# A change to a kernel

A Trainium2 kernel in raw Bass for eight cores. Each change is traced through the code before it is run; then its result is given, and at the end why.

## The inputs

The reference program's inputs, by name, type and shape, before any split over the cores:

~~~text
x: float32 [32, 128, 128]
ctx_1024: float32 [32, 120, 128]
itok_BxS2_0_2047: int32 [32, 120]
mask_SxS2_ik1: int32 [128, 120]
mask_1x1xSxS2_ik0: int32 [1, 1, 128, 120]
L0_xattn_Wq: float32 [128, 128]
L0_xattn_bq: float32 [128]
L0_xattn_Wk: float32 [128, 128]
L0_xattn_bk: float32 [128]
L0_xattn_Wv: float32 [128, 128]
L0_xattn_bv: float32 [128]
L0_xattn_Wp: float32 [128, 128]
L0_xattn_bp: float32 [128]
L0_ffn_fast_b: float32 [16, 16]
L0_ffn_w_fc: float32 [512, 128]
L0_ffn_w_proj: float32 [128, 512]
L0_ffn_u: float32 [512, 16]
L0_ffn_v: float32 [16, 128]
L0_ffn_gate: float32 []
L1_xattn_Wq: float32 [128, 128]
L1_xattn_Wk: float32 [128, 128]
L1_xattn_Wv: float32 [128, 128]
L1_ffn_Wg: float32 [128, 8]
L1_ffn_gamma: float32 [8, 128]
L1_ffn_beta: float32 [8, 128]
L1_ffn_W1: float32 [8, 128, 512]
L1_ffn_b1: float32 [8, 512]
L1_ffn_W2: float32 [8, 512, 128]
L1_ffn_b2: float32 [8, 128]
L2_xattn_Wq: float32 [8, 8]
L2_xattn_Wk: float32 [8, 8]
L2_xattn_Wv: float32 [8, 8]
L2_xattn_Wo: float32 [128, 128]
L2_xattn_bo: float32 [128]
L2_ffn_norm_g: float32 [128]
L2_ffn_norm_b: float32 [128]
L2_ffn_slot_g: float32 [128]
L2_ffn_slot_b: float32 [128]
L2_ffn_scale: float32 [1]
L2_ffn_slot_embeds: float32 [16, 64, 128]
L2_ffn_Wg: float32 [16, 128, 256]
L2_ffn_bg: float32 [16, 256]
L2_ffn_Wu: float32 [16, 128, 256]
L2_ffn_bu: float32 [16, 256]
L2_ffn_Wd: float32 [16, 256, 128]
L2_ffn_bd: float32 [16, 128]
L3_xattn_Wq: float32 [128, 128]
L3_xattn_bq: float32 [128]
L3_xattn_Wk: float32 [128, 128]
L3_xattn_bk: float32 [128]
L3_xattn_Wv: float32 [128, 128]
L3_xattn_bv: float32 [128]
L3_xattn_Wo: float32 [128, 128]
L3_xattn_bo: float32 [128]
L3_ffn_scale: float32 [128]
L3_ffn_centroids: float32 [8, 128]
L3_ffn_up_w: float32 [8, 128, 512]
L3_ffn_down_w: float32 [8, 256, 128]
~~~

## The kernel

This version passes the check below. Parts that the changes do not touch are left out, as marked.

~~~python
from contextlib import ExitStack
import numpy as np
import concourse.bass as bass
from concourse import mybir
F32 = mybir.dt.float32
BF16 = mybir.dt.bfloat16
F16 = mybir.dt.float16
I32 = mybir.dt.int32
ALU = mybir.AluOpType
ACT = mybir.ActivationFunctionType
AX = mybir.AxisListType
NCORES = 8
NBATCH, N, D = 32, 128, 128
S2 = 120
NB = NBATCH // NCORES
T = NB * N
H, HD = 16, 8
E1, F1 = 8, 512
E2, SL2, F2 = 16, 64, 256
NS = E2 * SL2
E3, F3 = 8, 256
F0, R0 = 512, 16
# ... lines 23 to 25 left out
BLK = 32
NJ = 128 // BLK
NK = H // NJ
# ... lines 29 to 40 left out
KEEP, N_KEEP = columns(rank=E1, selh=H, sel=E1, v1=D, wg1=E1, gamma=E1, beta=E1, b2=E1, b1=4 * E1, norm_g=1,
                       norm_b=1, slot_g=1, slot_b=1, scale3=1, bd=E2, cent=E3, bgu=4 * E2, bq3=1, bk3=1)
MID, N_MID = columns(fc=F0, pj=F0, q1=D, k1=D, o2=D, slots=NS // 128 * D)
LATE, N_LATE = columns(q3=D, k3=D, v3=D, o3=D)
TINY, N_TINY = columns(fbt=R0, v=D, ut=F0, q8=HD, k8=HD, v8=HD, e8=D)
ROWS = ("L0_xattn_bq", "L0_xattn_bk", "L0_xattn_bv", "L0_xattn_bp", "L2_xattn_bo", "L3_xattn_bv", "L3_xattn_bo")
# ... lines 47 to 51 left out
per("a1", mv=9, rs=3, xn=3 * NB, xn_ps=5, xnt=5, xb=1, kv_ps=2, k=1, vv=1, kexp=1, kn=3, q_ps=1, q=2, exp=1, qk=3,
    kvs_ps=2, qt_ps=1, kvm=1, qt=1, num_ps=2, o=4, ot_ps=2, ot=2, proj_ps=2, x=4, h_ps=4, relu=4, sq=4, dn_ps=2,
    v1_ps=1, v1_sb=1, t_ps=2, t_sb=2, s_ps=2, nm=4, p=2, pt_ps=2, pt=2, pv_ps=2, done=1)
# ... lines 55 to 60 left out
per("m2", xpt=1, lt_ps=8, mx=8, ex=8, rz=8, ed=8, pd_ps=8, pd=8, sl_ps=8, sl_high=8, sl_low=8,
    gu_ps=2 * E2, gelu=2 * E2, ht=2 * E2, high=2 * E2 - LAST2, last=LAST2, low=2 * E2, dn_ps=8, es=8,
    most=7, turn_ps=2, less=3, nmt=2, l_ps=1, even=5, odd=3, bd_ps=3, bd=3, gain=1, ctt=8, cm_ps=2, done=2)
per("m3", xx=1, xpt=3, xlo=1, ds_ps=1, top=7, up_ps=N3, silu=N3, sg=N3, hm=N3, high=N3, low=N3, dn_ps=N3, acc=E3 + 1, stored=2)
RUN = dict(a2=dict(at=0), a3=dict(at=1), m1=dict(mn=0, my=0), m2=dict(mn=1), m3=dict(mn=2, my=1))
CHUNK, PIECE = 2048, 512
# ... lines 67 to 78 stand in the diff
    first = sum(n for step, n in counts.items() if step < (e, c))
    return range(first, first + counts.get((e, c), 0))
def last_pieces():
    return range(pieces(E1, 0).stop, PIECES)
# ... lines 83 to 90 left out
def build(nc, t, out):
    ctx = ExitStack()
    with ctx:
# ... lines 94 to 98 left out
        loaded = semaphores("loaded_", ("x", "ct", "early", "rows", "c", "keep", "mid", "tiny", "mask", "late", "select", "first", "slots",
# ... lines 100 to 102 left out
        def by(name):
            return made[next(engine for engine, names in PREP.items() if name in names)]
        def ready(name, k=1):
            engine, names = next((engine, names) for engine, names in PREP.items() if name in names)
            return made[engine], [n for n, x in enumerate(names, 1) if x == name][k - 1]
# ... lines 108 to 116 left out
        SET = sb("SET", [D, NS])
        WFC = sb("WFC", [D, F0])
        WPJ = sb("WPJ", [128, F0 // 128, D])
        A1 = sb("A1", [D, D])
# ... lines 121 to 133 left out
        def vec(name, k=0, n=1):
            at, _ = KEEP[name]
            return KEP[:, at + k:at + k + n]
        def late(name):
            at, n = LATE[name]
            return LAT[:, at:at + n]
# ... lines 140 to 144 left out
        B1P = sb("B1P", [128, 4 * E1])
        CM2 = sb("CM2", [D, E3])
        CSB = sb("CSB", [128, E3])
        CSQ = sb("CSQ", [D, E3])
        SGB = sb("SGB", [D, 2])
        IDB = sb("IDB", [128, 128], BF16)
        ONE = sb("ONE", [128, 128])
# ... lines 152 to 160 left out
        CT = sb("CT", [D, NB, S2])
# ... lines 162 to 167 left out
        AQT = sb("AQT", [128, NB, D])
# ... lines 169 to 181 left out
        def aa(at, n, *shape):
            return part(AA, at, n, shape)
        QK = aa(0, 1024, 2, NB, D)
        VV = aa(1024, NB * (D + 1), NB, D + 1)
        KVM = aa(1600, NB * 144, NB, 144)
# ... lines 187 to 195 left out
        PTT = aa(3584, 512, NB, N)
        V1 = aa(4096, 512, NB, D)
# ... lines 198 to 201 left out
        MH = sb("MH", [128, NB, D])
        MHT = sb("MHT", [128, NB, D])
# ... lines 204 to 207 left out
        def ma(at, n, *shape):
            return part(MA, at, n, shape)
# ... lines 210 to 280 left out
        RAW = ma(0, N_MID)
        def mid(name):
# ... lines 283 to 289 stand in the diff
            at, n = TINY[name]
            return TIN[0:rows, at:at + n]
        ABS = SET[:, :].rearrange("p (a f) -> p a f", a=2)
        HALF = aa(3584, 1024, 2, F0)
        SCL = [m[:, :, :].rearrange("p b n -> p (b n)") for m in (MH, MHT)]
        FLAT = SMALL[:, :, :, :].rearrange("p a b e -> p (a b e)")
        FBV = FLAT[0:R0, 0:D]
        MKI = FLAT[:, 128:128 + 2 * S2].bitcast(I32).rearrange("p (a b) -> p a b", a=2)
        A8X = FLAT[0:HD, 384:384 + HD]
        BDV = aa(3280, 128)
        SE = mid("slots").rearrange("p (k d) -> p k d", k=8)
# ... lines 301 to 304 left out
        PS = ctx.enter_context(nc.psum_tensor("PS", [128, 8, 512], F32))
        def bank(k, lo=0, hi=512, rows=128):
            return PS[0:rows, k, lo:hi]
        def half4(k):
            return PS[:, k, 0:2 * N].rearrange("p (b n) -> p b n", b=2)
        def bank4(k, n=128, rows=128):
            return PS[0:rows, k, 0:4 * n].rearrange("p (b n) -> p b n", b=4)
# ... lines 312 to 316 left out
        def _(pool):
# ... lines 318 to 346 left out
            pool.tensor_tensor(KHL["a2"][:, 1, :], CT[:, :, :].rearrange("p b n -> p (b n)"), KHL["a2"][:, 0, :],
                               ALU.subtract).then_inc(by("k2l"), 1)
# ... lines 349 to 366 left out
            half, scale = HALF[:, 1, :], SCL[1]
            pool.wait_ge(*ready("compared"))
            step(pool.tensor_tensor(half, ABS[:, 1, :], half, ALU.subtract))
            pool.tensor_tensor(WPJ[:, :, :].rearrange("p c d -> p (c d)"), half, scale, ALU.mult).then_inc(by("wpj"), 1)
            pool.wait_ge(loaded["w1"], 16)
            def gain(k):
                for e in range(E1 // 2 * k, E1 // 2 * k + E1 // 2):
                    last = pool.tensor_scalar(W1G[:, e % (E1 // 2), :], W1[:, e, :], vec("gamma", e), WS, ALU.mult, ALU.mult)
                last.then_inc(by("w1g"), 1)
            gain(0)
            rstd(a1, "a1", 2)
            pool.wait_ge(*ready("slot_mv"))
            pool.tensor_tensor(SRS, SRS, EXPO[:, :], ALU.pow).then_inc(by("slot_rs"), 1)
            pool.wait_ge(*ready("slot_rs"))
            for k in range(8):
                last = pool.tensor_scalar(SE[:, k, :], SE[:, k, :], SMV[:, k, 0:1], SRS[:, k:k + 1], ALU.subtract, ALU.mult)
            last.then_inc(by("slot_xn"), 1)
            def attention(stage, bias):
# ... lines 385 to 387 left out
                pool.tensor_tensor(X[:, :, :], X[:, :, :], BC[:, bias, :].unsqueeze(1).to_broadcast([128, NB, D]),
# ... lines 389 to 393 left out
                    pool.tensor_tensor(ETL[u % 3][0:S2], ET[u % 2][0:S2], ETH[u % 3][0:S2], ALU.subtract).then_inc(sem["at_etl"], 1)
# ... lines 395 to 404 stand in the diff
                        pool.tensor_tensor(X[:, :, :], X[:, :, :], AN[:, :, :], ALU.add).then_inc(sem["m1_xx"], 1)
            def m2():
                v = turn("m2")
                def after(name, k=1):
                    pool.wait_ge(sem["m2_" + name], v("m2_" + name, k))
                def share(k):
                    after("rz", k + 1)
                    pool.tensor_tensor(ED[k % 5][:, :, :], ED[k % 5][:, :, :], RZ2[:, k, :].unsqueeze(2).to_broadcast([128, NB, N]),
# ... lines 413 to 449 left out
        def _(act):
            def copy(dst, src, name):
                act.activation(dst, src, ACT.Copy).then_inc(sem[name], 1)
            def wait(name, k=1):
                act.wait_ge(sem["a1_" + name], k)
            act.dma_start(CT[:, :, :], t["ct"]).then_inc(loaded["ct"], 16)
            act.wait_ge(loaded["ct"], 16)
            act.activation(KHL["a2"][:, 0, :], CT[:, :, :].rearrange("p b n -> p (b n)"), ACT.Copy).then_inc(by("k2h"), 1)
            wait("xn_ps", 1)
            copy(ANT[:, :, :], bank4(1), "a1_xnt")
            kq = QK[0:S2, 1, :, :]
            wait("k")
            act.activation(kq, kq, ACT.Exp).then_inc(sem["a1_kexp"], 1)
            wait("q", 2)
            act.activation(QK[:, 0, :, :], QK[:, 0, :, :], ACT.Exp).then_inc(sem["a1_exp"], 1)
            act.wait_ge(*ready("ones"))
            wait("kv_ps", 2)
            copy(VV[0:S2, :, 0:D], bank4(0, 128, S2), "a1_vv")
# ... lines 468 to 479 stand in the diff
                wait("ot_ps", h + 1)
                copy(ANT[:, 2 * h:2 * h + 2, :], half4((2, 6)[h]), "a1_ot")
            act.wait_ge(*ready("scales_pj"))
# ... lines 483 to 496 stand in the diff
                    wait("sq", c - 1)
                act.activation(R1[:, c % 2, :], bank((1, 2, 3, 0)[c]), ACT.Relu).then_inc(sem["a1_relu"], 1)
            def keys(stage, k):
                made = f"ke{stage[1]}"
                act.wait_ge(*ready(made + "_ps", k + 1))
                act.activation(KE[stage][:, k, :], bank(KEY_BANKS[stage][k], 0, NB * S2), ACT.Copy).then_inc(by(made), 1)
            def high(k):
                act.wait_ge(*ready("betar_ps"))
# ... lines 505 to 520 stand in the diff
                    last = act.activation(SS[:, b, :], SS[:, b, :], ACT.Exp, bias=NM1[:, b:b + 1], accum_out=SM1[:, b:b + 1])
                last.then_inc(sem["a1_p"], 1)
            for h in range(2):
# ... lines 524 to 534 stand in the diff
                def after(name, k=1):
                    act.wait_ge(sem["at_" + name], v("at_" + name, k))
                for h in range(2):
                    after("xn_ps", h + 1)
                    copy(ANT[:, 2 * h:2 * h + 2, :], half4((0, 6)[h]), "at_xnt")
                for h in range(2):
                    after("q_ps", h + 1)
                    act.activation(QHL[:, 0, 2 * N * h:2 * N * h + 2 * N], bank((1, 7)[h], 0, 2 * N), ACT.Identity,
                                   bias=0.0 if stage == "a2" else vec("bq3")).then_inc(sem["at_qh"], 1)
# ... lines 544 to 561 left out
                for u in range(UNITS):
# ... lines 563 to 566 left out
                    act.activation(ET[u % 2][0:S2].rearrange("p (a h) n -> p a (h n)", a=2), src, ACT.Exp,
                                   scale=float(HD) ** -0.5).then_inc(sem["at_exp"], 1)
# ... lines 569 to 572 left out
                    act.activation(ETH[u % 3][0:S2].rearrange("p (a h) n -> p a (h n)", a=2), src, ACT.Exp,
                                   scale=float(HD) ** -0.5).then_inc(sem["at_exp"], 1)
# ... lines 575 to 579 left out
                copy(ANT[:, 3, :], bank(4, 0, N), "at_ot")
            def m1():
                v = turn("m1")
                for s in range(M1N):
                    if s == 4:
                        act.wait_ge(sem["mn_xh_ps"], v("mn_xh_ps", 1))
# ... lines 586 to 592 stand in the diff
                            act.wait_ge(sem["m1_up_ps"], v("m1_up_ps", 4 * e + c + 1))
                            if e:
# ... lines 595 to 603 stand in the diff
                            chunk = p // (CHUNK // PIECE)
                            act.wait_ge(loaded[f"bounce{chunk % 2}"], 16 * (chunk // 2 + 1))
                            src, high_half, _ = piece(p)
                            act.activation(high_half, src, ACT.Copy, scale=WS).then_inc(by("wh"), 1)
# ... lines 608 to 614 left out
            def m2():
                v = turn("m2")
                def after(name, k=1):
                    act.wait_ge(sem["m2_" + name], v("m2_" + name, k))
                def dispatch(k):
# ... lines 620 to 622 left out
                    for b in range(NB):
                        last = act.activation(ED[k % 5][:, b, :], bank(LOGITS[k % 4], 128 * b, 128 * b + 128), ACT.Exp,
                                              bias=NM2[:, k, b:b + 1], accum_out=ZZ2[:, k, b:b + 1])
# ... lines 626 to 631 left out
                def slot_high(k):
                    after("sl_ps", k + 1)
                    act.activation(SLS[:, 2 * k:2 * k + 2, 0, :], bank(SLOTS[k % 2]).rearrange("p (a n) -> p a n", a=2), ACT.Identity,
                                   bias=vec("norm_b")).then_inc(sem["m2_sl_high"], 1)
                def gelu(n):
# ... lines 637 to 642 left out
                    act.activation(GL[e % 2][:, j, :], bank(GU[e % 2][j], 0, 256), ACT.Gelu, scale=1.0 / WS,
                                   bias=vec("bgu", n)).then_inc(sem["m2_gelu"], 1)
# ... lines 645 to 716 left out
        def _(dve):
# ... lines 718 to 750 left out
                dve.scalar_tensor_tensor(low_half, src, WS, high_half, ALU.mult, ALU.subtract).then_inc(by("wl"), 1)
            def a1():
                v = turn("a1")
                x = X
                def after(name, k=1):
                    dve.wait_ge(sem["a1_" + name], k)
# ... lines 757 to 765 left out
                dve.tensor_tensor(heads, raw, high.unsqueeze(2).to_broadcast([S2, 64, HD]), ALU.subtract).then_inc(sem["a1_k"], 1)
# ... lines 767 to 780 left out
                after("kn", 2)
# ... lines 782 to 791 stand in the diff
                    ps = bank((1, 3)[h]).rearrange("p (b n) -> p b n", b=2)
                    dve.tensor_tensor(KVM[:, 2 * h:2 * h + 2, 0:D], ps[:, :, 0:D],
                                      early("bd").unsqueeze(1).to_broadcast([128, 2, D]), ALU.mult)
# ... lines 795 to 800 stand in the diff
                    return dve.scalar_tensor_tensor(HALF[:, a, :], w, -1.0, HALF[:, a, :], ALU.mult, ALU.is_gt)
                dve.wait_ge(*ready("half"))
                dve.wait_ge(loaded["mid"], 16)
                step(compare(0))
                for h in range(2):
                    after("num_ps", h + 1)
                    ps = bank((0, 1)[h]).rearrange("p (b n) -> p b n", b=2)
                    dve.reciprocal(DIN[:, 2 * h:2 * h + 2, :], ps[:, :, D:D + H]).then_inc(sem["a1_o"], 1)
# ... lines 809 to 816 left out
                half = HALF[:, 0, :]
                step(dve.tensor_tensor(ABS[:, 0, :], ABS[:, 0, :], half, ALU.subtract))
                step(dve.tensor_tensor(ABS[:, 0, :], ABS[:, 0, :], SCL[0], ALU.mult))
                dve.wait_ge(*ready("low_ps"))
                dve.wait_ge(loaded["rows"], 16)
                dve.scalar_tensor_tensor(WFC[:, :], bank(7), GATE, ABS[:, 0, :], ALU.mult, ALU.add).then_inc(by("wfc"), 1)
# ... lines 823 to 826 left out
                for b in range(NB):
                    after("x", b // 2 + 1)
# ... lines 829 to 835 stand in the diff
                norm(v, "a1", 1, x)
                dve.wait_ge(*ready("half_pj"))
                compare(1).then_inc(by("compared"), 1)
                dve.wait_ge(loaded["keep"], 16)
                dve.tensor_scalar(BUS[:, :], vec("bgu", 2 * E2, 2 * E2), WS, None, ALU.mult)
                dve.tensor_scalar(CM2[:, :], vec("cent", 0, E3), -2.0, None, ALU.mult)
                dve.tensor_tensor(CSQ[:, :], vec("cent", 0, E3), vec("cent", 0, E3), ALU.mult).then_inc(by("cents"), 1)
# ... lines 843 to 846 left out
                dve.wait_ge(loaded["slots"], 16)
                for k in range(4):
                    dve.bn_stats(SST[:, k, :], SE[:, k, :])
                for h in range(2):
# ... lines 851 to 855 left out
                    if h == 0:
                        for k in range(4, 8):
                            other = dve.bn_stats(SST[:, k, :], SE[:, k, :])
                        other.then_inc(by("slot_stats"), 1)
                last.then_inc(sem["a1_mv"], 1)
                stats(v, "a1", 2, x, begun=True)
                dve.wait_ge(*ready("slot_stats"))
                for k in range(8):
                    last = dve.bn_aggr(SMV[:, k, :], SST[:, k, :])
                last.then_inc(by("slot_aggr"), 1)
                dve.wait_ge(*ready("slot_aggr"))
                dve.tensor_scalar(SRS, SMV[:, :, 1], LN_EPS, None, ALU.add).then_inc(by("slot_mv"), 1)
                norm(v, "a1", 2, x)
                dve.wait_ge(loaded["mask"], 32)
                dve.tensor_copy(IDB[:, :], IDN)
                dve.tensor_reduce(NEGL[:, :], IDN.rearrange("p (g a h) -> p a g h", g=4, a=2)[:, 1, :, :], AX.XY, ALU.max, negate=True)
                for g in range(NJ):
                    last = dve.tensor_copy(SELH[BLK * g:BLK * g + BLK, :], vec("selh", 0, H)[0:2 * H])
                last.then_inc(by("consts"), 1)
# ... lines 875 to 883 stand in the diff
                    after("s_ps", h + 1)
                    dve.tensor_tensor(SS[:, own, :], PS[:, (3, 1)[h], 0:2 * S2].rearrange("p (b n) -> p b n", b=2),
                                      MB1[:, :].unsqueeze(1).to_broadcast([128, 2, S2]), ALU.add).then_inc(sem["a1_nm"], 1)
                    after("nm", 2 * h + 1)
                    dve.tensor_reduce(NM1[:, own], SS[:, own, :], AX.X, ALU.max, negate=True).then_inc(sem["a1_nm"], 1)
# ... lines 889 to 894 stand in the diff
                for b in range(NB):
# ... lines 896 to 902 left out
                def after(name, k=1):
                    dve.wait_ge(sem["at_" + name], v("at_" + name, k))
# ... lines 905 to 985 left out
                def after(name, k=1):
                    dve.wait_ge(sem["m1_" + name], v("m1_" + name, k))
# ... lines 988 to 1050 left out
            def m2():
                v = turn("m2")
                x = X
                def after(name, k=1):
                    dve.wait_ge(sem["m2_" + name], v("m2_" + name, k))
# ... lines 1056 to 1084 left out
                def rows(k):
# ... lines 1086 to 1149 left out
                def after(name, k=1):
                    dve.wait_ge(sem["m3_" + name], v("m3_" + name, k))
# ... lines 1152 to 1209 left out
        def _(pe):
            mm = pe.matmul
            def flip(k, src, rows=128, cols=128, n=4):
                for b in range(n):
                    last = pe.transpose(PS[0:cols, k, rows * b:rows * b + rows], src[0:rows, b, :], IDN[0:rows, 0:rows])
                return last
# ... lines 1216 to 1220 left out
            def warm_up(k, n):
                table = EAR[:, 0:512].bitcast(BF16).rearrange("p (n a) -> p a n", a=2)[:, 1, :]
                for _ in range(n):
                    mm(bank(k), table[:, 0:128], table, start=True, stop=True)
            def warm(k, n):
                for _ in range(n):
                    mm(bank(k), SELX[:, SEL_QH, 0, :], SELX[:, SEL_QH, :, :], start=True, stop=True)
# ... lines 1228 to 1231 left out
            def a1():
                def after(name, k=1):
                    pe.wait_ge(sem["a1_" + name], k)
                def inc(ins, name):
                    ins.then_inc(sem["a1_" + name], 1)
                def beta_rows(r):
                    for g in range(4):
                        last = mm(bank(5)[BLK * g:BLK * g + BLK, :], BETAS[:, r, BLK * g:BLK * g + BLK], W1[:, 4 * r + g, :],
                                  start=(r == 0), stop=(r == 1))
                    return last
                def beta_columns():
# ... lines 1243 to 1249 stand in the diff
                    dst = bank(KEY_BANKS[stage][k], 0, NB * S2)
                    mm(dst, SELX[:, SEL_KH, k, :], KHL[stage][:, 0, :], start=True, stop=False)
                    mm(dst, SELX[:, SEL_KL, k, :], KHL[stage][:, 1, :], start=False, stop=True).then_inc(by(f"ke{stage[1]}_ps"), 1)
                def warm_ones(n):
                    table = ONE[:, :].bitcast(BF16)
# ... lines 1255 to 1267 stand in the diff
                    last = mm(bank(3, 128 * b, 128 * b + 128, S2), CT[:, b, :], early("wk0"), start=False, stop=(b == NB - 1))
                inc(last, "kv_ps")
                inc(turned(1, AN, "a1_xn", 1), "xn_ps")
                warm_ones(2)
# ... lines 1272 to 1274 left out
                inc(last, "q_ps")
                for b in range(NB):
                    last = mm(bank(0, 128 * b, 128 * b + 128, S2), CT[:, b, :], early("wv0"), start=False, stop=(b == NB - 1))
                inc(last, "kv_ps")
                pe.wait_ge(loaded["tiny"], 16)
                e8 = tiny("e8", HD)
                mm(bank(6, 0, D, R0), tiny("fbt"), tiny("v"), start=True, stop=True)
# ... lines 1282 to 1298 stand in the diff
                    for b in range(2):
# ... lines 1300 to 1322 stand in the diff
                        last = mm(half4((2, 6)[h])[:, b % 2, :], OO[:, b, :], IDN, start=False, stop=(b % 2 == 1))
                    inc(last, "ot_ps")
                for h in range(2):
                    after("ot", h + 1)
# ... lines 1327 to 1343 stand in the diff
                        last = pe.transpose(half4((0, 3)[h])[:, b % 2, :], AN[:, b, :], IDN)
                    inc(last, "xn_ps")
# ... lines 1346 to 1354 stand in the diff
                        after("sq", max(c, h) + 1)
                        for b in (2 * h, 2 * h + 1):
# ... lines 1357 to 1372 stand in the diff
                        last = pe.transpose(half4((0, 3)[h])[:, b % 2, :], AN[:, b, :], IDN)
                    inc(last, "xn_ps")
                for h in range(2):
                    after("xnt", h + 4)
                    mm(bank((1, 0)[h], 0, 2 * N), A1[:, :], ANT[:, 2 * h:2 * h + 2, :], start=True, stop=True).then_inc(sem["a1_t_ps"], 1)
                for h in range(2):
                    after("t_sb", h + 1)
# ... lines 1380 to 1386 stand in the diff
                        last = pe.transpose(bank((0, 3)[h], N * (b % 2), N * (b % 2) + N, S2), SS[:, b, :], IDN)
                    inc(last, "pt_ps")
                after("v1_sb")
                for h in range(2):
                    after("pt", h + 1)
# ... lines 1392 to 1397 stand in the diff
                last.then_inc(by("v3_ps"), 1)
                for k in range(NK):
                    pe.wait_ge(*(ready("ke2", 3 + k) if k < 2 else ready("ke3", k - 1)))
# ... lines 1401 to 1408 stand in the diff
                    pe.wait_ge(sem["at_" + name], v("at_" + name, k))
                if stage == "a2":
                    pe.wait_ge(*ready("masks"))
                    pe.wait_ge(*ready("consts"))
                    pe.wait_ge(*ready("ke2", NK))
                    pe.wait_ge(*ready("va2", 2))
                    pe.wait_ge(*ready("bda"))
                else:
                    pe.wait_ge(*ready("ke3", NK))
                    pe.wait_ge(*ready("va3", 2))
# ... lines 1419 to 1445 left out
                def scores(b, r):
# ... lines 1447 to 1456 left out
                    for k in range(NK):
                        for i, j in enumerate(js):
                            rows = slice(BLK * j, BLK * j + BLK)
# ... lines 1460 to 1463 left out
                def turned_scores(u):
# ... lines 1465 to 1474 left out
                    for k in range(NK):
                        for a, dst in enumerate(banks):
                            rows = slice(BLK * (2 * r + a), BLK * (2 * r + a) + BLK)
                            mm(bank(dst, N * k, N * k + N, S2), ke[rows, k, S2 * b:S2 * b + S2], QE[rows, k, N * b:N * b + N],
                               start=(stage == "a3" and k == 0), stop=False)
                def less_maxima(u):
# ... lines 1481 to 1484 left out
                    for k in range(NK):
                        for a, dst in enumerate(banks):
                            j = 2 * r + a
                            rows = slice(BLK * j, BLK * j + BLK)
# ... lines 1489 to 1544 left out
            def m1():
                v = turn("m1")
                def after(name, k=1):
                    pe.wait_ge(sem["m1_" + name], v("m1_" + name, k))
                for s in range(M1N):
                    if s == 5:
                        pe.wait_ge(loaded["w2"], 16)
                    if s == 0:
                        pe.wait_ge(*ready("consts", 1))
                    if s == 11:
                        pe.wait_ge(*ready("w1l", 1))
                        pe.wait_ge(*ready("b1p", 1))
                        pe.wait_ge(*ready("v3", 1))
                    if s == 11 + 4 * E1 // 4:
                        pe.wait_ge(*ready("w1l", 2))
# ... lines 1560 to 1569 stand in the diff
                        after("xht", 2)
# ... lines 1571 to 1573 left out
                    if s >= 11:
                        e, c = divmod(s - 11, 4)
                        if e < E1:
# ... lines 1577 to 1585 left out
                            if n == 0:
# ... lines 1587 to 1592 stand in the diff
                            for b in range(NB):
# ... lines 1594 to 1610 left out
                def after(name, k=1):
                    pe.wait_ge(sem["m2_" + name], v("m2_" + name, k))
# ... lines 1613 to 1720 left out
            def m3():
                v = turn("m3")
                def after(name, k=1):
                    pe.wait_ge(sem["m3_" + name], v("m3_" + name, k))
# ... lines 1725 to 1740 left out
                def down(n):
# ... lines 1742 to 1747 left out
                    for b in range(cols.start // N, cols.stop // N):
                        dst = downs(e, b)
                        h, l = (HMS[m % 4][:, i, N * b:N * b + N] for i in range(2))
                        half = e == E3 - 1 and b >= NB // 2
# ... lines 1752 to 1808 left out
def kernel(**inputs):
# ... lines 1810 to 1820 left out
    def select(*thirds):
# ... lines 1822 to 1829 left out
    every = dict(
        early=pack(EARLY, 128, wk0=g["L0_xattn_Wk"].T, wv0=g["L0_xattn_Wv"].T, wq0=g["L0_xattn_Wq"].T, wp0=g["L0_xattn_Wp"].T,
                   idn=eye, bd=(head[:, None] == head[None, :]).astype(np.float32)),
        keep=pack(KEEP, 128, rank=np.tile(np.arange(E1, 0, -1, dtype=np.float32), (128, 1)),
# ... lines 1834 to 1840 left out
        mid=pack(MID, 128, fc=g["L0_ffn_w_fc"].T, pj=g["L0_ffn_w_proj"].T.reshape(4, 128, D).transpose(1, 0, 2),
                 q1=g["L1_xattn_Wq"], k1=g["L1_xattn_Wk"], o2=g["L2_xattn_Wo"].T,
                 slots=g["L2_ffn_slot_embeds"].reshape(NS // 128, 128, D).transpose(1, 0, 2)),
        late=pack(LATE, 128, q3=g["L3_xattn_Wq"], k3=g["L3_xattn_Wk"], v3=g["L3_xattn_Wv"], o3=g["L3_xattn_Wo"]),
        tiny=pack(TINY, R0, fbt=g["L0_ffn_fast_b"].T, v=g["L0_ffn_v"], ut=g["L0_ffn_u"].T, q8=g["L2_xattn_Wq"],
                  k8=g["L2_xattn_Wk"], v8=g["L2_xattn_Wv"], e8=(np.arange(HD)[:, None] == dim[None, :]).astype(np.float32)),
        rows=np.concatenate([g[name].reshape(-1) for name in ROWS] + [g["L0_ffn_gate"].reshape(1), g["L2_ffn_scale"].reshape(1)])[None],
        select=np.stack([select(0, 1), select(2), select(0, 2), select(1)], axis=1),
        mask1=g["mask_SxS2_ik1"], mask2=g["mask_1x1xSxS2_ik0"].reshape(N, S2),
        w1=g["L1_ffn_W1"].transpose(1, 0, 2), w2=g["L1_ffn_W2"].reshape(E1, F1 // 128, 128, D).transpose(2, 0, 1, 3),
# ... lines 1851 to 1869 left out
~~~

## The check

Each version is built for the chip and then run in the instruction-level simulator with its race detector on. The run must end, and the outputs must be finite and agree with the reference within bounds. A version can fail by a data race, a semaphore race, a deadlock, NaN or inf, wrong values, a read of memory that it has not written, or a refusal by the build. The simulator fills memory that was never written with NaN and refuses most reads of bytes that still belong to an earlier tile.

## Change 1, to the kernel above

~~~diff
--- before.py
+++ after.py
@@ -67,12 +67,12 @@
 SPLIT = 3 * E2 * F2 + 2 * E3 * F3 + E3 * F3
 PIECES = SPLIT // PIECE
 PREP = dict(
-    pool=("one", "ones", "k2l", "betas", "va2", "va2", "wpj", "w1g", "slot_rs", "slot_xn", "va3", "va3", "w1g"),
-    scalar=("k2h", "fbv", "a8x", "abs", "a1w", "half", "half_pj", "o2", "betar", "k3h", "w1h", "ke2", "ke2", "ke2", "ke2", "ke3", "ke3", "ke3", "ke3", "set", "set",
+    pool=("one", "ones", "k2l", "betas", "va2", "va2", "wpj", "w1g", "slot_rs", "slot_xn", "w1g", "va3", "va3"),
+    scalar=("k2h", "fbv", "a8x", "a1w", "abs", "half", "half_pj", "o2", "betar", "w1h", "k3h", "ke2", "ke2", "ke2", "ke2", "ke3", "ke3", "ke3", "ke3", "set", "set",
             "w1h") + ("wh",) * PIECES,
-    vector=("scales", "bdv", "wfc", "scales_pj", "bda", "compared", "cents", "slot_stats", "slot_aggr", "slot_mv", "consts", "masks",
-            "sgb", "b1p", "k3l", "w1l", "v3", "w1l", "w1l") + ("wl",) * PIECES,
-    tensor=("tiny_ps", "a1w_ps", "sums_ps", "low_ps", "bda_ps", "o2_ps", "betar_ps", "ke2_ps", "k3_ps", "beta_ps", "ke2_ps", "ke2_ps", "ke2_ps",
+    vector=("bdv", "scales", "wfc", "scales_pj", "bda", "compared", "cents", "slot_stats", "slot_aggr", "slot_mv", "consts", "masks",
+            "sgb", "k3l", "b1p", "w1l", "v3", "w1l", "w1l") + ("wl",) * PIECES,
+    tensor=("tiny_ps", "a1w_ps", "low_ps", "sums_ps", "sums_pj_ps", "betar_ps", "bda_ps", "o2_ps", "k3_ps", "beta_ps", "ke2_ps", "ke2_ps", "ke2_ps", "ke2_ps",
             "v3_ps", "ke3_ps", "ke3_ps", "ke3_ps", "ke3_ps", "set_ps", "set_ps"))
 def pieces(e, c):
     counts = {(i, j): 2 if j == 2 else 1 for i in range(1, E1) for j in range(4) if (1, 0) < (i, j) < (E1 - 1, 2)}
@@ -283,7 +283,7 @@
             at, n = MID[name]
             return RAW[:, at:at + n]
         W1G = ma(2432, 2048, E1 // 2, F1)
-        V32 = ma(4480, NB * D, NB, D)
+        V32 = aa(0, NB * D, NB, D)
         KHL = {stage: ma(4992 + 480 * i, NB * S2).bitcast(F16).rearrange("p (a n) -> p a n", a=2) for i, stage in enumerate(KE)}
         TIN = ma(6400, N_TINY)
         def tiny(name, rows=R0):
@@ -395,10 +395,10 @@
             def m1():
                 v = turn("m1")
                 rstd(v, "mn")
+                pool.wait_ge(*ready("w1l", 2))
+                gain(1)
                 pool.wait_ge(*ready("v3"))
                 split("a3", V32[0:S2])
-                pool.wait_ge(*ready("w1l", 2))
-                gain(1)
                 for s in range(M1N):
                     if s == 3:
                         pool.wait_ge(sem["my_xn"], v("my_xn", NB))
@@ -468,12 +468,12 @@
             act.wait_ge(*ready("tiny_ps"))
             act.activation(FBV, bank(6, 0, D, R0), ACT.Copy).then_inc(by("fbv"), 1)
             act.activation(A8X, bank(6, 128, 128 + HD, HD), ACT.Copy).then_inc(by("a8x"), 1)
-            act.wait_ge(loaded["mid"], 16)
-            act.activation(ABS.rearrange("p a f -> p (a f)"), RAW[:, 0:2 * F0], ACT.Abs).then_inc(by("abs"), 1)
             wait("qt_ps")
             copy(AQT[:, :, :], bank4(2), "a1_qt")
             act.wait_ge(*ready("a1w_ps"))
-            act.activation(A1[:, :], bank(7, 0, 128), ACT.Copy).then_inc(by("a1w"), 1)
+            act.activation(A1[:, :], bank(5, 0, 128), ACT.Copy).then_inc(by("a1w"), 1)
+            act.wait_ge(loaded["mid"], 16)
+            act.activation(ABS.rearrange("p a f -> p (a f)"), RAW[:, 0:2 * F0], ACT.Abs).then_inc(by("abs"), 1)
             act.wait_ge(*ready("scales"))
             act.activation(HALF[:, 0, :], SCL[0], ACT.Copy, scale=0.5).then_inc(by("half"), 1)
             for h in range(2):
@@ -483,14 +483,11 @@
             act.activation(HALF[:, 1, :], SCL[1], ACT.Copy, scale=0.5).then_inc(by("half_pj"), 1)
             act.wait_ge(*ready("o2_ps"))
             act.activation(W2O[:, :], bank(7, 384, 512), ACT.Copy).then_inc(by("o2"), 1)
-            act.wait_ge(*ready("betar_ps"))
-            act.activation(AQT[:, :, :].rearrange("p b n -> p (b n)"), bank(5), ACT.Copy).then_inc(by("betar"), 1)
             for h in range(2):
                 wait("xn_ps", h + 2)
                 copy(ANT[:, 2 * h:2 * h + 2, :], half4((0, 3)[h]), "a1_xnt")
-            act.wait_ge(loaded["keep"], 16)
-            act.wait_ge(*ready("k3_ps"))
-            act.activation(KHL["a3"][:, 0, :], bank(7, 0, NB * S2), ACT.Identity, bias=vec("bk3")).then_inc(by("k3h"), 1)
+            act.wait_ge(*ready("betar_ps"))
+            act.activation(PTT[:, :, :].rearrange("p b n -> p (b n)"), bank(5), ACT.Copy).then_inc(by("betar"), 1)
             for c in range(4):
                 wait("h_ps", c + 1)
                 if c >= 2:
@@ -505,16 +502,17 @@
                 act.wait_ge(*ready("w1g", k + 1))
                 act.activation(W1S[:, E1 // 2 * k:E1 // 2 * k + E1 // 2, 0:F1], W1G, ACT.Copy).then_inc(by("w1h"), 1)
             high(0)
-            for k in range(NK):
-                keys("a2", k)
-            wait("v1_ps")
-            copy(V1[0:S2, :, :], bank4(2, D, S2), "a1_v1_sb")
             for h in range(2):
                 wait("xn_ps", h + 4)
                 copy(ANT[:, 2 * h:2 * h + 2, :], half4((0, 3)[h]), "a1_xnt")
             for h in range(2):
                 wait("t_ps", h + 1)
                 act.activation(AQT[:, 2 * h:2 * h + 2, :], half4((1, 0)[h]), ACT.Copy, scale=float(D) ** -0.5).then_inc(sem["a1_t_sb"], 1)
+            wait("v1_ps")
+            copy(V1[0:S2, :, :], bank4(2, D, S2), "a1_v1_sb")
+            act.wait_ge(loaded["keep"], 16)
+            act.wait_ge(*ready("k3_ps"))
+            act.activation(KHL["a3"][:, 0, :], bank(7, 0, NB * S2), ACT.Identity, bias=vec("bk3")).then_inc(by("k3h"), 1)
             for h in range(2):
                 wait("nm", 2 * h + 2)
                 for b in (2 * h, 2 * h + 1):
@@ -524,11 +522,13 @@
                 wait("pt_ps", h + 1)
                 copy(PTT[0:S2, 2 * h:2 * h + 2, :], PS[0:S2, (0, 3)[h], 0:2 * N].rearrange("p (b n) -> p b n", b=2), "a1_pt")
             for k in range(NK):
+                keys("a2", k)
+            for k in range(NK):
                 keys("a3", k)
-            act.wait_ge(*ready("sgb"))
-            for k in range(2):
+            def set_half(k):
+                act.wait_ge(*ready("sgb"))
                 act.wait_ge(*ready("set_ps", k + 1))
-                act.activation(SET[:, 512 * k:512 * k + 512], bank((6, 0)[k]), ACT.Identity, bias=SGB[:, 1:2],
+                act.activation(SET[:, 512 * k:512 * k + 512], bank(3 + k), ACT.Identity, bias=SGB[:, 1:2],
                                scale=SGB[:, 0:1]).then_inc(by("set"), 1)
             def attention(stage):
                 v = turn(stage)
@@ -586,7 +586,6 @@
                         copy(MHT[:, :, :].rearrange("p b n -> p (b n)").bitcast(F16)[:, 0:T], bank(1), "m1_xht")
                     if s == 11:
                         act.wait_ge(*ready("b1p", 1))
-                        act.wait_ge(*ready("va3", 2))
                     if s >= 11:
                         e, c = divmod(s - 11, 4)
                         if e < E1:
@@ -595,9 +594,11 @@
                                 act.wait_ge(sem["m1_dn_ps"], v("m1_dn_ps", 4 * (e - 1) + c + 1))
                             act.activation(HID[:, c, :], bank(5 + (4 * e + c) % 3), ACT.Relu, scale=1.0 / WS,
                                            bias=B1P[:, 4 * e + c:4 * e + c + 1]).then_inc(sem["m1_ring"], 1)
-                        if (e, c) == (0, 1):
+                        if (e, c) == (0, 0):
                             act.wait_ge(sem["m1_xn_ps"], v("m1_xn_ps", 1))
                             copy(ANT[:, :, :], bank4(0), "m1_xht")
+                        if e == 0 and 1 <= c <= 2:
+                            set_half(c - 1)
                         if (e, c) == (1, 1):
                             high(1)
                         for p in last_pieces() if (e, c) == (E1, 0) else pieces(e, c):
@@ -782,10 +783,8 @@
                 dve.tensor_tensor(heads, heads, inverse.unsqueeze(2).to_broadcast([S2, 64, HD]), ALU.mult).then_inc(sem["a1_kn"], 1)
                 after("qk", 1)
                 dve.reciprocal(QKR[:, 0:64], QKS[:, 0:64]).then_inc(sem["a1_qk"], 1)
-                dve.wait_ge(*ready("sums_ps"))
-                dve.tensor_scalar(SCL[0], bank(4), 1.0 / D, 1e-5, ALU.mult, ALU.max).then_inc(by("scales"), 1)
                 dve.wait_ge(loaded["early"], 16)
-                dve.wait_ge(*ready("tiny_ps"))
+                dve.wait_ge(*ready("a8x"))
                 dve.tensor_tensor(BDV, bank(6, 256, 384), early("bd"), ALU.mult).then_inc(by("bdv"), 1)
                 for h in range(2):
                     after("kvs_ps", h + 1)
@@ -795,6 +794,8 @@
                     last = dve.tensor_tensor(KVM[:, 2 * h:2 * h + 2, D:D + H], ps[:, :, D:D + 1].to_broadcast([128, 2, H]),
                                              BD[:, :, 0].unsqueeze(1).to_broadcast([128, 2, H]), ALU.mult)
                 last.then_inc(sem["a1_kvm"], 1)
+                dve.wait_ge(*ready("sums_ps"))
+                dve.tensor_scalar(SCL[0], bank(4), 1.0 / D, 1e-5, ALU.mult, ALU.max).then_inc(by("scales"), 1)
                 def compare(a):
                     w = RAW[:, F0 * a:F0 * a + F0]
                     dve.tensor_tensor(ABS[:, a, :], w, HALF[:, a, :], ALU.is_gt)
@@ -829,7 +830,8 @@
                     last = dve.bn_stats(AST[:, b, :], x[:, b, :])
                 last.then_inc(sem["a1_mv"], 1)
                 stats(v, "a1", 1, x, begun=True)
-                dve.tensor_scalar(SCL[1].rearrange("p (c d) -> p c d", c=4), bank(5, 0, 128).unsqueeze(1).to_broadcast([128, 4, D]),
+                dve.wait_ge(*ready("sums_pj_ps"))
+                dve.tensor_scalar(SCL[1].rearrange("p (c d) -> p c d", c=4), bank(0, 0, 128).unsqueeze(1).to_broadcast([128, 4, D]),
                                   1.0 / F0, 1e-5, ALU.mult, ALU.max).then_inc(by("scales_pj"), 1)
                 dve.wait_ge(*ready("bda_ps"))
                 dve.tensor_tensor(BDA[:, :], bank(4, 0, D), early("bd"), ALU.mult).then_inc(by("bda"), 1)
@@ -875,9 +877,6 @@
                 dve.tensor_scalar(MB1[:, :], MKI[:, 0, :], 0.0, -BIG, ALU.is_equal, ALU.mult)
                 dve.tensor_scalar(MB2[:, :], MKI[:, 1, :], 0.0, -1e20, ALU.is_equal, ALU.mult).then_inc(by("masks"), 1)
                 dve.tensor_scalar(SGB[:, :], vec("slot_g", 0, 2), SCALE2, None, ALU.mult).then_inc(by("sgb"), 1)
-                dve.wait_ge(*ready("beta_ps"))
-                dve.tensor_tensor(B1P[:, :], bank(6, 136, 136 + 4 * E1), vec("b1", 0, 4 * E1), ALU.add)
-                dve.tensor_copy(CSB[:, :], bank(6, 168, 168 + E3)).then_inc(by("b1p"), 1)
                 dve.wait_ge(*ready("masks"))
                 for h in range(2):
                     own = slice(2 * h, 2 * h + 2)
@@ -889,6 +888,9 @@
                 dve.wait_ge(*ready("k3h"))
                 dve.scalar_tensor_tensor(KHL["a3"][:, 1, :], bank(7, 0, NB * S2), vec("bk3"), KHL["a3"][:, 0, :], ALU.add,
                                          ALU.subtract).then_inc(by("k3l"), 1)
+                dve.wait_ge(*ready("beta_ps"))
+                dve.tensor_tensor(B1P[:, :], bank(6, 136, 136 + 4 * E1), vec("b1", 0, 4 * E1), ALU.add)
+                dve.tensor_copy(CSB[:, :], bank(6, 168, 168 + E3)).then_inc(by("b1p"), 1)
                 low(0)
                 after("p", 2)
                 step(dve.reciprocal(RM1[:, :], SM1[:, :]))
@@ -1243,7 +1245,7 @@
                     rows = IDN.rearrange("p (g r) -> p r g", g=4)[:, 0:2, :]
                     b1 = bank(6, 136, 136 + 4 * E1).rearrange("p (r g c) -> p r g c", r=2, g=4)
                     for c in range(4):
-                        mm(b1[:, :, :, c], AQT[:, c, :], rows, start=True, stop=True)
+                        mm(b1[:, :, :, c], PTT[:, c, :], rows, start=True, stop=True)
                     pe.wait_ge(*ready("cents"))
                     mm(bank(6, 168, 168 + E3), ONE[:, :], CSQ[:, :], start=True, stop=True).then_inc(by("beta_ps"), 1)
                 def keys(stage, k):
@@ -1255,13 +1257,12 @@
                     for _ in range(n):
                         mm(bank(7, 0, 256), table[:, 0:128], table, start=True, stop=True)
                 pe.wait_ge(*ready("one"))
-                warm_ones(16)
+                warm_ones(14)
                 pe.wait_ge(loaded["first"], 16)
                 for k, row, n in ((3, BK0, S2), (0, BV0, S2), (2, BQ0, N)):
-                    warm_ones(3)
                     mm(bank(k, 0, T, n), ONE[0:1, 0:n], FIRST[:, D * row:D * row + D].unsqueeze(1).to_broadcast([1, NB, D]),
                        start=True, stop=False)
-                warm_ones(8)
+                warm_ones(2)
                 pe.wait_ge(loaded["ct"], 16)
                 pe.wait_ge(loaded["early"], 16)
                 for b in range(NB):
@@ -1282,17 +1283,13 @@
                 mm(bank(6, 128, 128 + HD, HD), tiny("q8", HD), tiny("k8", HD), start=True, stop=True)
                 mm(bank(6, 256, 384), e8, tiny("v8", HD).unsqueeze(1).to_broadcast([HD, H, HD]), start=True,
                    stop=True).then_inc(by("tiny_ps"), 1)
-                warm_ones(6)
+                warm_ones(3)
                 after("exp")
                 inc(flip(2, QK[:, 0]), "qt_ps")
                 pe.wait_ge(loaded["mid"], 16)
-                mm(bank(7, 0, 128), mid("q1"), mid("k1"), start=True, stop=True).then_inc(by("a1w_ps"), 1)
-                pe.wait_ge(*ready("ones"))
-                pe.wait_ge(*ready("abs"))
-                mm(bank(4), ONE[:, :], ABS[:, 0, :], start=True, stop=True)
-                for c in range(4):
-                    last = mm(bank(5, 0, D), ONE[:, :], ABS[:, 1, D * c:D * c + D], start=(c == 0), stop=(c == 3))
-                last.then_inc(by("sums_ps"), 1)
+                mm(bank(5, 0, 128), mid("q1"), mid("k1"), start=True, stop=True).then_inc(by("a1w_ps"), 1)
+                pe.wait_ge(*ready("fbv"))
+                mm(bank(7), FBV, tiny("ut"), start=True, stop=True).then_inc(by("low_ps"), 1)
                 after("kn", 3)
                 after("vv")
                 for h in range(2):
@@ -1300,23 +1297,19 @@
                         last = mm(bank((1, 3)[h], 256 * b, 256 * b + D + 1), QK[0:S2, 1, 2 * h + b, :],
                                   VV[0:S2, 2 * h + b, :], start=True, stop=True)
                     inc(last, "kvs_ps")
-                pe.wait_ge(*ready("a1w"))
-                pe.wait_ge(*ready("fbv"))
-                mm(bank(7), FBV, tiny("ut"), start=True, stop=True).then_inc(by("low_ps"), 1)
-                pe.wait_ge(*ready("a8x"))
-                pe.wait_ge(*ready("half"))
-                mm(bank(4, 0, D), e8, A8X.unsqueeze(1).to_broadcast([HD, H, HD]), start=True, stop=True).then_inc(by("bda_ps"), 1)
+                pe.wait_ge(*ready("abs"))
+                mm(bank(4), ONE[:, :], ABS[:, 0, :], start=True, stop=True).then_inc(by("sums_ps"), 1)
                 after("qt")
+                after("kvm")
+                for h in range(2):
+                    for b in range(2):
+                        last = mm(bank((0, 1)[h], 256 * b, 256 * b + D + H), AQT[:, 2 * h + b, :], KVM[:, 2 * h + b, :],
+                                  start=True, stop=True)
+                    inc(last, "num_ps")
                 after("qk", 3)
                 pe.wait_ge(*ready("bdv"))
                 for b in range(NB):
                     mm(half4((2, 6)[b // 2])[:, b % 2, :], QK[:, 0, b, :], IDN, start=(b % 2 == 0), stop=False)
-                after("kvm")
-                for h in range(2):
-                    for b in range(2):
-                        last = mm(bank((0, 1)[h], 256 * b, 256 * b + D + H), AQT[:, 2 * h + b, :], KVM[:, 2 * h + b, :],
-                                  start=True, stop=True)
-                    inc(last, "num_ps")
                 for h in range(2):
                     after("o", h + 3)
                     for b in (2 * h, 2 * h + 1):
@@ -1327,17 +1320,19 @@
                     for b in (2 * h, 2 * h + 1):
                         last = mm(half4((3, 2)[h])[:, b % 2, :], ANT[:, b, :], early("wp0"), start=True, stop=True)
                     inc(last, "proj_ps")
+                for c in range(4):
+                    last = mm(bank(0, 0, D), ONE[:, :], ABS[:, 1, D * c:D * c + D], start=(c == 0), stop=(c == 3))
+                last.then_inc(by("sums_pj_ps"), 1)
+                pe.wait_ge(*ready("betas"))
+                pe.wait_ge(loaded["w1"], 16)
+                pe.wait_ge(*ready("a1w"))
+                beta_rows(0)
+                beta_rows(1).then_inc(by("betar_ps"), 1)
+                pe.wait_ge(*ready("a8x"))
+                pe.wait_ge(*ready("half"))
+                mm(bank(4, 0, D), e8, A8X.unsqueeze(1).to_broadcast([HD, H, HD]), start=True, stop=True).then_inc(by("bda_ps"), 1)
                 pe.wait_ge(*ready("wfc"))
                 mm(bank(7, 384, 512), BDV, mid("o2"), start=True, stop=True).then_inc(by("o2_ps"), 1)
-                pe.wait_ge(*ready("betas"))
-                pe.wait_ge(loaded["w1"], 16)
-                pe.wait_ge(*ready("scales_pj"))
-                beta_rows(0)
-                beta_rows(1).then_inc(by("betar_ps"), 1)
-                pe.wait_ge(loaded["select"], 16)
-                pe.wait_ge(*ready("k2l"))
-                pe.wait_ge(*ready("bda"))
-                keys("a2", 0)
                 for h in range(2):
                     for b in (2 * h, 2 * h + 1):
                         after("xn", NB + b + 1)
@@ -1346,9 +1341,6 @@
                 after("xnt", 3)
                 for c in range(4):
                     inc(mm(bank((1, 2, 3, 0)[c]), WFC[:, 128 * c:128 * c + 128], ANT[:, :, :], start=True, stop=True), "h_ps")
-                pe.wait_ge(loaded["late"], 16)
-                pe.wait_ge(*ready("o2"))
-                mm(bank(7, 0, NB * S2), late("k3"), CT[:, :, :], start=True, stop=True).then_inc(by("k3_ps"), 1)
                 pe.wait_ge(*ready("wpj"))
                 for h in range(2):
                     for c in range(4):
@@ -1357,16 +1349,13 @@
                             last = mm(half4(1 + h)[:, b % 2, :], R2[:, c, 128 * b:128 * b + 128], WPJ[:, c, :],
                                       start=(c == 0 and b % 2 == 0), stop=(c == 3 and b % 2 == 1))
                     inc(last, "dn_ps")
-                pe.wait_ge(*ready("betar"))
-                beta_columns()
-                keys("a2", 1)
-                for k in (2, 3):
-                    pe.wait_ge(*ready("ke2", k - 1))
-                    keys("a2", k)
                 after("x", 4)
                 for b in range(NB):
                     last = mm(bank(2, 128 * b, 128 * b + 128, S2), CT[:, b, :], vec("v1", 0, D), start=True, stop=True)
                 inc(last, "v1_ps")
+                pe.wait_ge(loaded["late"], 16)
+                pe.wait_ge(*ready("o2"))
+                mm(bank(7, 0, NB * S2), late("k3"), CT[:, :, :], start=True, stop=True).then_inc(by("k3_ps"), 1)
                 for h in range(2):
                     for b in (2 * h, 2 * h + 1):
                         after("xn", 2 * NB + b + 1)
@@ -1380,7 +1369,14 @@
                     for b in (2 * h, 2 * h + 1):
                         last = mm(bank((3, 1)[h], S2 * (b % 2), S2 * (b % 2) + S2), AQT[:, b, :], CT[:, b, :], start=True, stop=True)
                     inc(last, "s_ps")
-                warm_up(0, 5)
+                pe.wait_ge(*ready("betar"))
+                pe.wait_ge(*ready("o2"))
+                beta_columns()
+                pe.wait_ge(loaded["select"], 16)
+                pe.wait_ge(*ready("k2l"))
+                pe.wait_ge(*ready("bda"))
+                keys("a2", 0)
+                keys("a2", 1)
                 for h in range(2):
                     after("p", h + 1)
                     for b in (2 * h, 2 * h + 1):
@@ -1392,6 +1388,9 @@
                     for b in (2 * h, 2 * h + 1):
                         last = mm(half4(1 + h)[:, b % 2, :], PTT[0:S2, b, :], V1[0:S2, b, :], start=True, stop=True)
                     inc(last, "pv_ps")
+                for k in (2, 3):
+                    pe.wait_ge(*ready("ke2", k - 1))
+                    keys("a2", k)
                 pe.wait_ge(*ready("k3l"))
                 for b in range(NB):
                     last = mm(bank(7, 128 * b, 128 * b + 128, S2), CT[:, b, :], late("v3"), start=True, stop=True)
@@ -1401,8 +1400,9 @@
                     keys("a3", k)
                 pe.wait_ge(*ready("slot_xn"))
                 pe.wait_ge(*ready("b1p"))
-                flip(6, SE[:, 0:4, :]).then_inc(by("set_ps"), 1)
-                flip(0, SE[:, 4:8, :]).then_inc(by("set_ps"), 1)
+                flip(3, SE[:, 0:4, :]).then_inc(by("set_ps"), 1)
+                pe.wait_ge(*ready("ke3", 3))
+                flip(4, SE[:, 4:8, :]).then_inc(by("set_ps"), 1)
             def attention(stage):
                 v = turn(stage)
                 def after(name, k=1):
@@ -1560,10 +1560,9 @@
                     if s == 11 + 4 * E1 // 2:
                         pe.wait_ge(*ready("w1l", 3))
                     if s == 3:
-                        pe.wait_ge(*ready("set", 2))
-                        warm(5, 6)
                         turned(1, MH, "mn_xh", v("mn_xh", 1)).then_inc(sem["mn_xh_ps"], 1)
-                        warm(5, 4)
+                        pe.wait_ge(*ready("ke3", NK))
+                        warm(5, 3)
                     if s == 11 + 1:
                         turned(0, AN, "my_xn", v("my_xn", 1)).then_inc(sem["m1_xn_ps"], 1)
                     if s == 11 + 3:
@@ -1587,6 +1586,8 @@
                                 after("xlo")
                             mm(bank(5 + n % 3), high, flat[:, T:2 * T], start=False, stop=True).then_inc(sem["m1_up_ps"], 1)
                         if 1 <= e <= E1:
+                            if c == 0 and e == 1:
+                                pe.wait_ge(*ready("set", 2))
                             if c == 0 and e >= 3:
                                 after("acc", e - 2 + (e > 4))
                             after("ring", 4 * (e - 1) + c + 1)
~~~

### Trace

1. The hunks in order.
- PREP: reorders names and adds `sums_pj_ps`.
- `V32` moves from `ma(4480…)` to `aa(0,512)`.
- Pool m1: `gain(1)` now precedes `split("a3")`.
- Act: `a1w` reads bank 5 and precedes `abs`; `betar` goes to PTT and sits after the `xnt` copies; `k3h`, V1 and the a2 keys are later; `set_half` reads banks 3 and 4 inside m1; the `va3` wait is dropped; the ANT copy is one trip earlier.
- Vector: `bdv` waits on `a8x`; `scales` follows KVM; `scales_pj` reads bank 0; `b1p` follows `k3l`.
- PE: fewer warm-ups; `a1w` to bank 5; low, sums, num, sums_pj, betar, k3, beta columns and keys move; set flips go to banks 3 and 4; the waits in m1 change.

2. Does each `ready` index still match the order of issue?
- Scalar code: k2h, fbv, a8x, a1w, abs, half, half_pj, o2, betar, w1h, k3h, ke2×4, ke3×4, set at (0,1) and (0,2), w1h at (1,1), then wh. `pieces` begins after (1,0), and `high(1)` stands before the pieces of (1,1). The tuple agrees.
- Vector: bdv, scales, wfc, scales_pj, bda, …, sgb, k3l, b1p, w1l. The printed part agrees.
- Tensor: tiny, a1w, low, sums, sums_pj, betar, bda, o2, k3, beta, ke2×4, v3, ke3×4, set×2. Agrees.
- Pool: `gain(1)` gives w1g before the two va3. Agrees.

3. Bank 5. `a1w_ps` is written there, Act copies it, and `beta_rows` follows `pe.wait_ge(*ready("a1w"))`. The reader of betar is Act, and PE waits `ready("betar")` before `beta_columns` and the a2 keys. Bank 7 no longer holds a1w, so `low_ps` needs only `fbv` and its own queue order after the warm-ups. `o2_ps` waits wfc, k3 waits o2, and v3 waits k3l.

4. Bank 4: sums, then `bda_ps` behind `ready("half")`. Act makes half only after `scales`, which is the read of bank 4. Keys wait `bda`.

5. Bank 0 for sums_pj. The last earlier readers are the vector num operations; PE has waited `after("o", 4)`. The next writer is the transpose for `xn_ps`, behind `after("xn", NB + b + 1)`. Vector issues `norm(v, "a1", 1, x)` after the `scales_pj` read, and the Trainium skill (TensorE page) calls that queue strict FIFO. Closed. ABS[:,1] is overwritten by `compare(1)` only after half_pj, which follows scales_pj and so sums_pj.

6. Was the dropped `ready("ones")` protecting ONE? The first warm-ups use ONE after `ready("one")`, and Act waits `ones` before filling VV, so PE's `after("vv")` carries it to the kvs matmuls.

7. PTT now carries betar: `aa(3584, 512)` is the same bytes as HALF[:,0]. Vector last reads that half in the ABS subtraction before wfc. Act issues betar after its `o2_ps` wait; PE gave o2_ps only after `ready("wfc")`. So the write follows the read. Then `pt` overwrites PTT: PE issues `beta_columns` ahead of `pt_ps`, and matmuls complete in program order on PE, so Act's `wait("pt_ps")` covers it. SS coexisted with PTT before. Where R1 and R2 lie is left out; they are written between betar and its use. Only an overlap with 3584–4095 would hurt, and no printed line shows one.

8. Which wait went with the moved `beta_columns()`? It holds `ready("cents")`, formerly PE's route to `loaded["keep"]` before `vec("v1", 0, D)` is read in v1_ps. Is KEEP now unordered? PE still does `after("x", 4)`. Vector waits keep before `cents`, before the loop around dn; the last two x increments depend on dn_ps. The increment lines are left out, but `after("x", b // 2 + 1)` shows that the first two belong to the projection, and the rest are awaited before v1 after dn. The order holds if vector makes them, which the surrounding `dve` loop indicates. Act waits keep itself before `vec("bk3")`.

9. Key banks. The table is left out. Waits `ke2` k−1 for k = 2, 3 and `ke3` k−1 imply two alternating banks; betar's wait guards 5, bda's guards 4. On that reading `ready("ke3", 3)` frees bank 4 for `flip(4, …)`, and `ready("ke3", NK)` frees bank 5 before `warm(5, 3)`. Bank 3 was read by the pt copy, and PE waited `pt` 2 earlier.

10. Deadlock around the late a2 keys. PE issues keys 0 and 1 without waiting for ke2, then transposes SS, waits pt, does pv, and waits ke2 1. Act does nm, p, pt, and then keys; pt needs only pt_ps. No cycle. Vector does nm, k3h, k3l, beta_ps, low(0): Act makes k3h after v1_sb, and PE issues k3 before s_ps. The beta columns need betar, o2 and cents, all earlier. Closed.

11. Early chain: PE sums waits abs; Act abs follows qt and a1w, whose PE parts are issued earlier. Vector KVM precedes its `sums_ps` wait, so num gets KVM. No cycle. BDV's wait on a8x implies tiny_ps and removes an overlap of two readers of bank 6.

12. In m1, Act at s=11 waits `m1_xn_ps`, which PE issues at s=12 before its own up matmul. PE at s=12 needs `my_xn`, not the second ring value from Act. At s=14 it waits xht 2, given. At s=15 (e=1, c=0) it waits set 2, which Act made at s=12 and s=13. Up matmuls use banks 5, 6, 7 while set_half reads 3 and 4; bank 6 is guarded by b1p, 7 by v3 at s=11. The bank of the s=14 matmul is left out.

13. V32 over QK[:,0]: its PE readers finished before `ot_ps`; v3 is written after v3_ps, far later. Then `split("a3")` waits v3. Act's va3 wait guarded the old MA bytes, and those no longer hold V32. Other AA aliases in m1 are left out. `gain(1)` still waits w1l 2, which follows v3 on vector, so pool's new order adds no cycle. W1G's bytes are unchanged.

14. No printed line gives a fault. The riskiest new access is betar in PTT, closed by Act's `o2_ps` wait on one side and by pt_ps on the other; next is v1's read of KEEP, closed by `after("x", 4)`. Residual risk is in the unseen AA layout. The forecast is that the version will pass.

Verdict before the run: it passes the check (chance of passing: 80 in 100).

### Result

The version passed the check. It also gave the right result on a Trainium2 chip.

## Why change 1 passed

A near version failed with a data race:

~~~text
PsumBankConflict: PSUM bank conflict (core 0): DVE READ(PS) and the earlier Activation READ(PS) both use PSUM bank 6, partitions 0-31, and nothing orders them: the earlier instruction is Activation instruction #8 and engine DVE is only synchronized with Activation instructions through #5.
Prior Instruction I-308 : ACT Activation out=[dt.float32@SMALL_set+384:[[416, 8], [1, 8]]] in=[dt.float32@PS_set+3200:[[4096, 8], [1, 8]], 0, 1, 0] func=ActivationFunctionType.Copy  update:S[made_by_scalar]++1
[cut]
~~~

From that version to this one:

~~~diff
--- before.py
+++ after.py
@@ -785,5 +785,5 @@
                 dve.reciprocal(QKR[:, 0:64], QKS[:, 0:64]).then_inc(sem["a1_qk"], 1)
                 dve.wait_ge(loaded["early"], 16)
-                dve.wait_ge(*ready("tiny_ps"))
+                dve.wait_ge(*ready("a8x"))
                 dve.tensor_tensor(BDV, bank(6, 256, 384), early("bd"), ALU.mult).then_inc(by("bdv"), 1)
                 for h in range(2):
~~~

The easiest break is PSUM bank 6. Scalar reads it for FBV and A8X; vector reads `bank(6, 256, 384)` for BDV. The columns differ, but the PSUM page of the Trainium skill counts two engines on one bank and 32-partition quadrant as a collision, reads against reads included.

Before the change, vector waited on `sums_ps` ahead of BDV. PE gave that after `ready("abs")`, and scalar made `abs` after `a8x`, so both scalar reads were finished. The change moves the `sums_ps` wait behind KVM, so that route no longer covers BDV.

The near version kept `dve.wait_ge(*ready("tiny_ps"))`. That shows only that PE has written bank 6. Its message names the A8X activation: `SMALL_set+384` is A8X, and `PS_set+3200` is 6·512 + 128, the first column of `bank(6, 128, 128 + HD, HD)`. It was Activation instruction #8, while vector was synchronized only through #5. The DVE side is BDV: only its wait differs, the KVM reads that follow it use banks 1 and 3, and everything after the moved `sums_ps` wait is ordered behind A8X through `abs`.

`dve.wait_ge(*ready("a8x"))` orders BDV after that read, after FBV earlier on the same FIFO queue, and, through scalar's own `tiny_ps` wait, after the matmul. The simulator passed, and the chip run gave the right result.

The trace in hindsight. The forecast was right. Step 11 decided it: BDV's wait on `a8x` "removes an overlap of two readers of bank 6". It did not say that the old `sums_ps` wait had given this order through `abs`, and step 14 named betar in PTT as the riskiest access instead. 

Step 7 (R1 and R2), step 8 (the x increments), step 9 (the key-bank table), step 12 (the s=14 bank) and step 13 (AA aliases, and what the `va3` wait guarded) rest on left-out lines. The pass settles those doubts for the simulator's checks, and the chip run settles the result there.

To carry over. When a wait is moved later on one engine, check whether it also ordered that engine's PSUM reads after another engine's reads of the same bank and quadrant; a wait on the matmul that filled the bank does not.
